# A change to a kernel

A Trainium2 kernel in raw Bass. Each change is traced through the code before it is run; then its result is given, and at the end why.

## The inputs

From the reference program:

~~~python
kernel_name = 'mk_adaln_d1_jaxref_r8_7e6d00'
_drawn_inputs = setup_inputs
def setup_inputs(seed: int=0):
    np.random.seed(seed)
    _w = jnp.asarray
    def _L0_attn_setup():
        import jax, jax.numpy as jnp
        import numpy as np
        B, S, D = (8, 256, 128)
        EPS = 1e-07
        def _loc_weights(steps):
            idx = jnp.arange(steps)
            location = jnp.abs(idx[None, :] - idx[:, None]).astype(jnp.float32)
            lw = 1.0 / (location + EPS) * (location != 0).astype(jnp.float32)
            return lw
        key = jax.random.key(seed)
        kx, kw = jax.random.split(key)
        x = jax.random.normal(kx, (B, S, D), dtype=jnp.float32)
        limit = float(np.sqrt(6.0 / (D + D)))
        W = jax.random.uniform(kw, (D, D), dtype=jnp.float32, minval=-limit, maxval=limit)
        b = jnp.zeros((D,), dtype=jnp.float32)
        return {'x': x, 'W': W, 'b': b}
    _L0_attn_in = _L0_attn_setup()
    def _L0_ffn_setup():
        import jax, jax.numpy as jnp
        import numpy as np
        D_MODEL, D_FF, N_EXPERTS, TOP_K = (128, 512, 8, 2)
        BATCH, SEQ = (2, 256)
        key = jax.random.key(seed)
        ks = jax.random.split(key, 10)
        s = 0.02
        return {'x': jax.random.normal(ks[0], (BATCH, SEQ, D_MODEL), jnp.float32), 'Wg': jax.random.normal(ks[1], (D_MODEL, N_EXPERTS), jnp.float32) * s, 'W1': jax.random.normal(ks[2], (N_EXPERTS, D_MODEL, D_FF), jnp.float32) * s, 'b1': jnp.zeros((N_EXPERTS, D_FF), jnp.float32), 'W2': jax.random.normal(ks[3], (N_EXPERTS, D_FF, D_MODEL), jnp.float32) * s, 'b2': jnp.zeros((N_EXPERTS, D_MODEL), jnp.float32), 'Ws1': jax.random.normal(ks[4], (D_MODEL, D_FF), jnp.float32) * s, 'bs1': jnp.zeros((D_FF,), jnp.float32), 'Ws2': jax.random.normal(ks[5], (D_FF, D_MODEL), jnp.float32) * s, 'bs2': jnp.zeros((D_MODEL,), jnp.float32)}
    _L0_ffn_in = _L0_ffn_setup()
    _L0_c = _w((lambda *s: np.random.randn(*s).astype(np.float32) * 0.05)(8, 128))
    _L0_wmod = _w((lambda *s: np.random.randn(*s).astype(np.float32) * 0.05)(128, 6 * 128) * 128 ** (-0.5))
    _d = {'L0_attn_x': _L0_attn_in['x'], 'L0_attn_W': _L0_attn_in['W'], 'L0_attn_b': _L0_attn_in['b'], 'L0_ffn_Wg': _L0_ffn_in['Wg'], 'L0_ffn_W1': _L0_ffn_in['W1'], 'L0_ffn_b1': _L0_ffn_in['b1'], 'L0_ffn_W2': _L0_ffn_in['W2'], 'L0_ffn_b2': _L0_ffn_in['b2'], 'L0_ffn_Ws1': _L0_ffn_in['Ws1'], 'L0_ffn_bs1': _L0_ffn_in['bs1'], 'L0_ffn_Ws2': _L0_ffn_in['Ws2'], 'L0_ffn_bs2': _L0_ffn_in['bs2'], 'L0_c': _L0_c, 'L0_wmod': _L0_wmod}
    _x0 = _d['L0_attn_x']
    _d['L0_attn_x'] = jax.random.normal(jax.random.fold_in(jax.random.key(seed), 1), (8, 1024, 128), dtype=_x0.dtype)
    del _x0
    return _d
def setup_inputs(seed=0):
    import zlib
    import numpy as np
    out = dict(_drawn_inputs(seed))
    spreads = {'L0_attn_b': (0.0, 0.8),
     'L0_ffn_b1': (0.0, 0.8),
     'L0_ffn_b2': (0.0, 0.462),
     'L0_ffn_bs1': (0.0, 0.8),
     'L0_ffn_bs2': (0.0, 0.336)}
    factors = {'L0_attn_W': 8.0,
     'L0_ffn_Wg': 2.872,
     'L0_ffn_W1': 5.207,
     'L0_ffn_W2': 4.073,
     'L0_ffn_Ws1': 3.706,
     'L0_ffn_Ws2': 2.849}
    for name, (base, spread) in spreads.items():
        noise = np.random.default_rng([zlib.crc32(name.encode()), seed]).standard_normal(out[name].shape)
        drawn = base * np.exp(spread * noise) if base else spread * noise
        out[name] = jnp.asarray(drawn.astype(out[name].dtype))
    for name, factor in factors.items():
        out[name] = (out[name] * factor).astype(out[name].dtype)
    return out
~~~

## The kernel

This version passes the check below. Parts that the changes do not touch are left out, as marked.

~~~python
from contextlib import ExitStack
import numpy as np
import concourse.bass as bass
from concourse import mybir
F32 = mybir.dt.float32
F32R = mybir.dt.float32r
I32 = mybir.dt.int32
U32 = mybir.dt.uint32
ALU = mybir.AluOpType
ACT = mybir.ActivationFunctionType
AX = mybir.AxisListType
P = 128
B, S, D = 8, 1024, 128
G = S // P
T = B * S
E, F = 8, 512
# ... lines 17 to 20 left out
SMALL = 256
K = TILE // P
# ... lines 23 to 27 left out
SPARE = E * REGION
# ... lines 29 to 34 left out
EPS_ATT = 1e-7
# ... lines 36 to 41 left out
AHEAD = 2 + (B - 2) // 2
# ... lines 43 to 55 left out
class Chain:
    def __init__(self, eng, sem, start):
        self.eng, self.sem, self.start, self.n = eng, sem, start, 0
    def __call__(self, ins, wait=True):
        ins.then_inc(self.sem, 1)
        self.n += 1
        if wait:
            self.eng.wait_ge(self.sem, self.now())
    def now(self):
        return self.start + self.n
def adaln_moe(nc, x, c_t, wmod, w_att, b_att, wg, packs, out):
    with ExitStack() as ctx:
        def sb(name, shape, dt=F32):
            return ctx.enter_context(nc.sbuf_tensor(name, shape, dt))
        def ps(name, shape):
            return ctx.enter_context(nc.psum_tensor(name, shape, F32))
        def sem(name):
            return ctx.enter_context(nc.semaphore(name))
# ... lines 74 to 80 stand in the diff
        minus_half = sb("minus_half", [P, B * G])
        expert_no = sb("expert_no", [P, G, E])
# ... lines 83 to 94 left out
        mod = sb("mod", [P, B, 5, D])
# ... lines 96 to 102 left out
        shift = sb("shift", [P, B * G])
        stats2 = sb("stats2", [P, G, 6])
# ... lines 105 to 115 stand in the diff
        normal = [a.rearrange("p (g d) -> p g d", g=G) for a in
                  (w_ring[:, PACK:PACK + NORMAL], w_ring[:, PACK + NORMAL:PACK + 2 * NORMAL], rows_all[:, 0:NORMAL])]
        work = sb("work", [P, 4 * S + 2 * G * ROW])
        prob = work[:, 0:4 * S].rearrange("p (t s) -> p t s", t=4)
        att_gate = work[:, 4 * S:5 * S].rearrange("p (b d) -> p b d", b=B)
        silu_b = work[:, 5 * S:6 * S].rearrange("p (b q) -> p b q", b=B)
        h_hi, h_lo, q_hi, q_lo = ([sb(f"{n}{i}", [D, S], F32R) for i in range(2)] for n in ("h_hi", "h_lo", "q_hi", "q_lo"))
        watt_hi = sb("watt_hi", [D, D], F32R)
        watt_lo = sb("watt_lo", [D, D], F32R)
        den = sb("den", [P, G])
        rden = sb("rden", [P, G])
        row_1 = sb("row_1", [P, G, ROW])
        last_1 = work[:, 4 * S:4 * S + G * ROW].rearrange("p (g r) -> p g r", g=G)
        last_2 = work[:, 4 * S + G * ROW:4 * S + 2 * G * ROW].rearrange("p (g r) -> p g r", g=G)
# ... lines 130 to 164 left out
        rows_1, rows_2 = (row_1, last_1), (row_2, last_2)
# ... lines 166 to 175 left out
        score = ps("score", [P, 4, 512])
        value = ps("value", [P, 3, 512])
# ... lines 178 to 185 stand in the diff
        shared_loaded = sem("shared_loaded")
        const_ready = sem("const_ready")
# ... lines 188 to 193 left out
        last_step = sem("last_step")
# ... lines 195 to 203 left out
        ln1_pool_step = sem("ln1_pool_step")
        ln1_rstd = sem("ln1_rstd")
# ... lines 206 to 211 stand in the diff
        h_hi_ready = sem("h_hi_ready")
        h_split = sem("h_split")
# ... lines 214 to 217 left out
        qt_ready = sem("qt_ready")
        score_ready = sem("score_ready")
# ... lines 220 to 226 stand in the diff
        rden_ready = sem("rden_ready")
        ln2_step = sem("ln2_step")
        ln2_moments = sem("ln2_moments")
        ln2_pool_step = sem("ln2_pool_step")
        ln2_rstd = sem("ln2_rstd")
        ln2_xhat = sem("ln2_xhat")
        ln2_mod_step = sem("ln2_mod_step")
        ln2_h = sem("ln2_h")
        second_rows = sem("second_rows")
        last_second = sem("last_second")
        h2t_ps_ready = sem("h2t_ps_ready")
# ... lines 238 to 245 left out
        rank_used = sem("rank_used")
        carried = sem("carried")
        slots_ready = sem("slots_ready")
        scattered = [sem(f"scattered{i}") for i in range(2)]
# ... lines 250 to 285 left out
        def wait(eng, on, count):
            if not isinstance(count, int) or count > 0:
                eng.wait_ge(on, count)
        def exists(b):
            return not isinstance(b, int) or 0 <= b < B
# ... lines 291 to 293 left out
        def wait_alone(eng, *waits):
            for on, v in waits:
                wait(eng, on, v)
                if not isinstance(v, int):
                    eng.sem_inc(places_passed, 1)
        @block.sync
        def _(sp):
# ... lines 301 to 315 left out
            for e in range(E):
                at = sp.value_load(pad_at[0:1, e:e + 1], min_val=0, max_val=SPARE - SMALL)
# ... lines 318 to 323 left out
            for par in range(2):
                sp.wait_ge(scattered[par], 16 * 2 * G * B // 2)
# ... lines 326 to 345 left out
            def store(i):
                b, half = fin_parts[i]
                sp.wait_ge(fin_ready, i + 1)
                at = slice(0, G) if half is None else slice(half * K, half * K + K)
                sp.dma_start(out_v[b, :, at.start * D:at.stop * D],
                             res[:, b * G + at.start:b * G + at.stop, :].rearrange("p g d -> p (g d)")).then_inc(stored, 16)
# ... lines 352 to 360 left out
        def _(pool):
            def rstd_1(b0, b1):
                pool.wait_ge(ln1_moments, b1)
                rs = rstd[:, b0 * G:b1 * G]
                nc.gpsimd.tensor_scalar(rs, moments[:, b0 * G:b1 * G, 1], EPS_LN, None, ALU.add).then_inc(ln1_pool_step, b1 - b0)
                pool.wait_ge(ln1_pool_step, b1)
                nc.gpsimd.tensor_tensor(rs, rs, minus_half[:, 0:(b1 - b0) * G], ALU.pow).then_inc(ln1_rstd, b1 - b0)
            step = Chain(pool, const_step, 0)
            nc.gpsimd.iota(lw_mask[:, :].rearrange("p (g q) -> p g q", q=P), pattern=[[1, 2 * G - 1], [G, P]],
# ... lines 370 to 381 stand in the diff
            step(nc.gpsimd.memset(ones[:, :], 1.0), wait=False)
            for rows in normal:
                step(nc.gpsimd.memset(rows[:, :, D:D + 1], 1.0), wait=False)
            pool.wait_ge(const_step, step.now())
            rstd_1(0, 1)
            step(nc.gpsimd.memset(carry[:, :], 0.0), wait=False)
            step(nc.gpsimd.memset(sums[:, :, :, :], 0.0), wait=False)
            for sums_of in prefix:
                step(nc.gpsimd.memset(sums_of[:, 0:G // 2, :], 0.0), wait=False)
            step(nc.gpsimd.iota(expert_no[:, :, :], pattern=[[0, G], [1, E]], base=0, channel_multiplier=0,
                                allow_small_or_imprecise_dtypes=True), wait=False)
            step(nc.gpsimd.iota(token_no[:, :], pattern=[[1, G]], base=0, channel_multiplier=G,
                                allow_small_or_imprecise_dtypes=True), wait=False)
            step(nc.gpsimd.iota(region_at[:, :], pattern=[[REGION, E]], base=0, channel_multiplier=0,
                                allow_small_or_imprecise_dtypes=True), wait=False)
            step(nc.gpsimd.iota(tile_no[:, :, :], pattern=[[1, LARGE_TILES], [0, E]], base=0, channel_multiplier=0,
                                allow_small_or_imprecise_dtypes=True), wait=False)
            step(nc.gpsimd.iota(pad_rows[:, :, D:D + 1].bitcast(I32), pattern=[[0, SMALL // P]], base=NOWHERE, channel_multiplier=0))
            nc.gpsimd.tensor_copy(carry[0:1, :], region_at[0:1, :]).then_inc(const_ready, 1)
            def modulation(b0, b1, start):
                pool.wait_ge(mod_evac, 2 * b1)
                step = Chain(pool, mod_step, start)
                for at in (0, 2):
                    shift_, scale = (mod[:, b0:b1, at + i, :] for i in range(2))
                    gate = att_gate[:, b0:b1, :] if at == 0 else mod[:, b0:b1, 4, :]
                    sz = half_sign[:, b0:b1, :]
                    step(nc.gpsimd.tensor_scalar(scale, scale, 1.0, None, ALU.add), wait=False)
                    step(nc.gpsimd.tensor_scalar(sz, gate, 0.0, -0.5, ALU.is_ge, ALU.add))
                    step(nc.gpsimd.tensor_tensor(gate, gate, sz, ALU.mult))
                    step(nc.gpsimd.tensor_scalar(gate, gate, 0.125, 4.0, ALU.max, ALU.mult))
                    step(nc.gpsimd.tensor_tensor(gate, gate, sz, ALU.mult))
                    if at == 0:
                        step(nc.gpsimd.tensor_tensor(scale, scale, gate, ALU.mult), wait=False)
                        step(nc.gpsimd.tensor_tensor(shift_, shift_, gate, ALU.mult))
                return start + step.n
            def add_shift(b):
                pool.wait_ge(ln1_xhat, b + 1)
# ... lines 419 to 438 stand in the diff
                                             (rows_1, rows_2)[k][b % 2][:, g, :], None).then_inc(scattered[b % 2], 16)
# ... lines 440 to 486 stand in the diff
                par, n = pos % RING, FRONT + CYCLE * i + pos
                if rows_of(pos) == TILE:
# ... lines 489 to 504 left out
        def _(act):
# ... lines 506 to 511 left out
            nc.scalar.activation(silu[:, :], c_sb[:, :], ACT.Exp, scale=-1.0).then_inc(silu_exp, 1)
            act.wait_ge(distance_ready, 1)
            nc.scalar.activation(lw[:, :], lw_mask[:, :], ACT.Abs).then_inc(distance_abs, 1)
            def modulation(n0, n1):
                for n in range(n0, n1):
                    act.wait_ge(mod_ps_ready, n + 1)
                    if n % 2 == 0:
                        nc.scalar.activation(att_gate[:, n // 2, :], value[:, n % 3, 2 * D:3 * D], ACT.Copy)
                        nc.scalar.activation(mod[:, n // 2, 0:2, :].rearrange("p m d -> p (m d)"),
                                             value[:, n % 3, 0:2 * D], ACT.Copy).then_inc(mod_evac, 1)
                    else:
                        nc.scalar.activation(mod[:, n // 2, 2:5, :].rearrange("p m d -> p (m d)"),
                                             value[:, n % 3, 0:3 * D], ACT.Copy).then_inc(mod_evac, 1)
# ... lines 525 to 531 stand in the diff
                                               scale=rstd[:, at:at + 1], bias=shift[:, at:at + 1])
                if g1 == G:
                    ins.then_inc(ln1_xhat, 1)
            def transposed(b, par, half, bank=misc[:, :]):
                wait_alone(act, (ht_ps_ready, 2 * b + half + 1))
                at = slice(half * 512, half * 512 + 512)
                nc.scalar.activation(h_f[half], bank, ACT.Identity,
                                     scale=mod_col[:, 2, bass.ds(b, 1)], bias=mod_col[:, 0, bass.ds(b, 1)]).then_inc(ht_ready, 1)
                act.wait_ge(ht_ready, 2 * b + half + 1)
                nc.scalar.activation(h_hi[par][:, at], h_f[half], ACT.Copy).then_inc(h_hi_ready, 1)
# ... lines 542 to 545 left out
            def weights(b, t):
                act.wait_ge(score_used, G * b + t + 1)
                nc.scalar.activation(prob[:, t % 4, :], prob[:, t % 4, :], ACT.Tanh).then_inc(tanh_done, 1)
                act.wait_ge(tanh_done, G * b + t + 1)
                nc.scalar.activation(prob[:, t % 4, :], prob[:, t % 4, :], ACT.Exp).then_inc(exp_done, 1)
            def second_copy(b):
                act.wait_ge(ln2_h, b + 1)
                nc.scalar.activation(rows_2[b % 2][:, :, 0:D], rows_1[b % 2][:, :, 0:D], ACT.Copy).then_inc(second_rows, 1)
            def stage_h2t(b, half, bank=misc[:, :]):
                act.wait_ge(h2t_ps_ready, 2 * b + half + 1)
                nc.scalar.activation(h2_t[:, b * S + half * 512:b * S + half * 512 + 512], bank, ACT.Identity,
                                     scale=mod_col[:, 3, b:b + 1], bias=mod_col[:, 1, b:b + 1]).then_inc(h2t_staged, 1)
            def gap_exponent(b):
                act.wait_ge(gap_ready, b + 1)
                nc.scalar.activation(gap_e[:, :], gap[:, :], ACT.Exp).then_inc(gap_exp, 1)
            def batch(b, par):
# ... lines 562 to 568 left out
                if exists(b - 2):
                    gap_exponent(b - 2)
# ... lines 571 to 575 left out
                if exists(b + 1):
                    transposed(b + 1, 1 - par, 1)
                weights(b, 2)
                if exists(b + 1):
# ... lines 580 to 583 left out
                if exists(b + 1):
                    queries(b + 1, 1 - par, 1)
                for part in ahead_2[1:2]:
                    normalise(b + 2, *part)
# ... lines 588 to 601 stand in the diff
                if b == 0:
                    normalise(b + 2)
# ... lines 604 to 614 left out
            def split_x(n, par, src):
                wait(act, up_ready, HALVES * (n - 1))
                rows = src.shape[-1]
                nc.scalar.activation(xt_hi[par][:, 0:rows], src, ACT.Copy).then_inc(x_hi_ready, 1)
# ... lines 619 to 628 left out
            def shared_rows(n):
                return h2_t[:, n * TILE:(n + 1) * TILE]
            act.wait_ge(shared_loaded, 16)
# ... lines 632 to 646 stand in the diff
            split_x(4, 0, shared_rows(4))
            relu(3, w_shared, 1)
            split_x(5, 1, shared_rows(5))
            gap_exponent(B - 1)
            act.wait_ge(h2t_staged, 2 * B)
            for n in range(4, FRONT):
                if 5 < n + 1 < FRONT:
                    split_x(n + 1, (n + 1) % 2, shared_rows(n + 1))
# ... lines 655 to 659 left out
            def expert_x(i, pos):
                act.wait_ge(xt_ps_ready, CYCLE * i + pos + 1)
                split_x(FRONT + CYCLE * i + pos, pos % 2, xt_ps[:, 0:rows_of(pos)])
# ... lines 663 to 695 left out
        def _(dve):
# ... lines 697 to 709 left out
            def shift_1(b0, b1):
                dve.wait_ge(ln1_rstd, b1)
                nc.vector.scalar_tensor_tensor(out=shift[:, b0 * G:b1 * G], in0=moments[:, b0 * G:b1 * G, 0], scalar=-1.0,
                                               in1=rstd[:, b0 * G:b1 * G], op0=ALU.mult, op1=ALU.mult).then_inc(ln1_ready, b1 - b0)
            def moments_2(b):
                moments_of(b, stats2, moments2, ln2_step, ln2_moments, (att_added, b + 1))
# ... lines 716 to 721 left out
            nc.vector.tensor_copy(silu_b[:, :, :], silu[:, :].rearrange("p (b o) -> p b o", o=1).to_broadcast([P, B, P])).then_inc(silu_ready, 1)
# ... lines 723 to 729 left out
            lw_chain(nc.vector.tensor_scalar(lw[:, :], lw[:, :], EPS_ATT, None, ALU.add))
            def location_weights(t):
                at = slice((G - 1 - t) * P, (G - t) * P)
                lw_chain(nc.vector.reciprocal(lw[:, at], lw[:, at]))
                lw_chain(nc.vector.scalar_tensor_tensor(out=lw[:, at], in0=lw_mask[:, at], scalar=0.0, in1=lw[:, at], op0=ALU.not_equal, op1=ALU.mult))
            def split_h(b, par, half):
                at = slice(half * 512, half * 512 + 512)
                dve.wait_ge(h_hi_ready, 2 * b + half + 1)
                nc.vector.tensor_tensor(h_lo[par][:, at], h_f[half], h_hi[par][:, at].bitcast(F32), ALU.subtract).then_inc(h_split, 1)
            def split_q(b, par, half, bank=misc[:, :]):
                at = slice(half * 512, half * 512 + 512)
                dve.wait_ge(q_hi_ready, 2 * b + half + 1)
                nc.vector.scalar_tensor_tensor(out=q_lo[par][:, at], in0=bank, scalar=batt_sb[:, 0:1], in1=q_hi[par][:, at].bitcast(F32),
                                               op0=ALU.add, op1=ALU.subtract).then_inc(qt_ready, 1)
            half_w = lw[:, (G - 1) * P:(G - 1) * P + S // 2], lw[:, (G - 1) * P + S // 2:(G - 1) * P + S]
            lw_chain(nc.vector.reciprocal(half_w[0], half_w[0]))
            dve.wait_ge(watt_hi_ready, 1)
            nc.vector.tensor_tensor(watt_lo[:, :], watt_sb[:, :], watt_hi[:, :].bitcast(F32), ALU.subtract).then_inc(watt_split, 1)
# ... lines 748 to 750 left out
            for half in range(2):
                split_q(0, 0, half, score[:, 2 + half, :])
# ... lines 753 to 764 stand in the diff
                ins.then_inc(ln2_xhat, 1)
            def weigh(b, t):
                if isinstance(b, int) and b == 0 and t > 0:
                    location_weights(t)
                dve.wait_ge(score_ready, G * b + t + 1)
                wait(dve, value_step, G * b + t - 3)
# ... lines 771 to 799 stand in the diff
                nc.vector.tensor_copy(logits[:, :, :].rearrange("p g e -> p (g e)"), misc[:, 0:G * E]).then_inc(logits_ready, 1)
                wait_alone(dve, (logits_ready, b + 1))
# ... lines 802 to 808 left out
                nc.vector.tensor_tensor(gap[:, :], top_v[:, :, 1], top_v[:, :, 0], ALU.subtract).then_inc(gap_ready, 1)
                return step
            def count_chosen(b, step):
                dve.wait_ge(route_step, step.now())
                step(nc.vector.tensor_copy(top_f[:, :, :], top_i[:, :, :]))
                step(nc.vector.tensor_tensor(hot_1[:, :, :], expert_no[:, :, :], top_f[:, :, 0:1].to_broadcast([P, G, E]), ALU.is_equal), wait=False)
                step(nc.vector.tensor_tensor(hot_2[:, :, :], expert_no[:, :, :], top_f[:, :, 1:2].to_broadcast([P, G, E]), ALU.is_equal))
                own = slice(G // 2, G // 2 + G)
                step(nc.vector.tensor_tensor(prefix[0][:, own, :], hot_1[:, :, :], hot_2[:, :, :], ALU.add))
                wait(dve, rank_ps_ready, b)
                for i in range(3):
                    to, by = prefix[1 - i % 2] if i < 2 else prefix[2], slice(G // 2 - 2 ** i, G // 2 + G - 2 ** i)
                    ins = nc.vector.tensor_tensor(to[:, own, :], prefix[i % 2][:, own, :], prefix[i % 2][:, by, :], ALU.add)
# ... lines 822 to 825 left out
            def take_ranks(b):
                dve.wait_ge(rank_ps_ready, b + 1)
                rank = misc[:, 0:E].rearrange("p (o e) -> p o e", o=1).to_broadcast([P, G, E])
                nc.vector.tensor_tensor(place[:, :, :], earlier[:, 0:G, :], rank, ALU.add).then_inc(rank_used, 1)
                nc.vector.tensor_tensor(carry[:, :], carry[:, :], earlier[:, G, :], ALU.add).then_inc(carried, 1)
            def assign(b):
                first_rows, other_rows = rows_1[b % 2], rows_2[b % 2]
                step = Chain(dve, route_step, ROUTE * b + CHOOSE)
                dve.wait_ge(rank_used, b + 1)
                dve.wait_ge(carried, b + 1)
                step(nc.vector.tensor_tensor(hot_1[:, :, :], hot_1[:, :, :], place[:, :, :], ALU.mult), wait=False)
                step(nc.vector.tensor_tensor(hot_2[:, :, :], hot_2[:, :, :], place[:, :, :], ALU.mult))
                step(nc.vector.tensor_reduce(slot_f[:, 0, :], hot_1[:, :, :], AX.X, ALU.add), wait=False)
                step(nc.vector.tensor_reduce(slot_f[:, 1, :], hot_2[:, :, :], AX.X, ALU.add))
                dve.wait_ge(gap_exp, b + 1)
                step(nc.vector.tensor_scalar(gap_1[:, :], gap_e[:, :], 1.0, None, ALU.add))
                step(nc.vector.reciprocal(w_first[:, :], gap_1[:, :]))
                step(nc.vector.tensor_tensor(w_second[:, :], w_first[:, :], gap_e[:, :], ALU.mult))
                dve.wait_ge(ln2_h, b + 1)
                step(nc.vector.tensor_copy(slot[b % 2][:, :, :], slot_f[:, :, :]), wait=False)
                step(nc.vector.tensor_copy(first_rows[:, :, D + 1], w_first[:, :]), wait=False)
                step(nc.vector.tensor_copy(other_rows[:, :, D + 1], w_second[:, :]), wait=False)
                step(nc.vector.tensor_copy(first_rows[:, :, D].bitcast(I32), token_no[:, :]), wait=False)
                step(nc.vector.tensor_scalar(other_rows[:, :, D].bitcast(I32), token_no[:, :], float(T), None, ALU.add))
                nc.vector.tensor_scalar(token_no[:, :], token_no[:, :], float(S), None, ALU.add).then_inc(slots_ready, 1)
                dve.wait_ge(slots_ready, b + 1)
                assert CHOOSE + step.n == ROUTE, step.n
            def split_x(n, par, src):
                dve.wait_ge(x_hi_ready, n + 1)
                rows = src.shape[-1]
                nc.vector.tensor_tensor(xt_lo[par][:, 0:rows], src, xt_hi[par][:, 0:rows].bitcast(F32), ALU.subtract).then_inc(x_split, 1)
            def split_w(m, par, w):
                dve.wait_ge(w_hi_ready, m + 1)
                nc.vector.tensor_tensor(w1_lo[par], w[:, 0:F], w1_hi[par].bitcast(F32), ALU.subtract).then_inc(w_split, 1)
            def batch(b, par):
                weigh(b, 0)
                if exists(b - 2):
# ... lines 863 to 865 left out
                if b == 1:
                    moments_1(AHEAD)
                    shift_1(3, AHEAD)
                weigh(b, 1)
                if exists(b - 2):
# ... lines 871 to 904 stand in the diff
                    moments_1(AHEAD + 2)
# ... lines 906 to 932 stand in the diff
                step(nc.vector.tensor_tensor(last_xhat[:, :, :], last_xhat[:, :, :], scale, ALU.mult))
                nc.vector.tensor_tensor(last_1[:, :, 0:D], last_xhat[:, :, :], shift_, ALU.add).then_inc(ln2_h, 1)
                nc.vector.tensor_tensor(last_2[:, :, 0:D], last_xhat[:, :, :], shift_, ALU.add).then_inc(last_second, 1)
            batches(dve, batch)
            def shared(n):
                par, half = n % 2, n % 2
                dve.wait_ge(down_ready, n + 1)
                step = Chain(dve, y_step, 2 * n)
                bias = w_shared[:, B2_AT:PACK].rearrange("p (o d) -> p o d", o=1).to_broadcast([P, K, D])
                step(nc.vector.tensor_tensor(tile_y[par][:, :, :], yacc[par].rearrange("p (k d) -> p k d", k=K), bias, ALU.add))
                gate = mod[:, n // 2:n // 2 + 1, 4, :].to_broadcast([P, K, D])
                step(nc.vector.tensor_tensor(tile_y[par][:, :, :], tile_y[par][:, :, :], gate, ALU.mult))
                r = res[:, (n // 2) * G + K * half:(n // 2) * G + K * half + K, :]
# ... lines 946 to 955 stand in the diff
            split_x(3, 1, shared_rows(3))
            last_rows()
            count_chosen(B - 1, choose(B - 1))
            split_x(4, 0, shared_rows(4))
            shared(1)
            take_ranks(B - 1)
            shared(2)
            dve.wait_ge(total_ps_ready, 1)
            step = Chain(dve, table_step, 0)
            step(nc.vector.tensor_tensor(count[:, :], misc[:, 0:E], region_at[:, :], ALU.subtract))
            nc.vector.tensor_tensor(pad_at[:, :], count[:, :], region_at[:, :], ALU.add).then_inc(counted, 1)
            assign(B - 1)
            split_x(5, 1, shared_rows(5))
            shared(3)
            own, before_ = slice(E // 2, E // 2 + E), slice(E // 2 - 1, E // 2 + E - 1)
            def tiles_up_to(kind, rows, size, rounding):
# ... lines 972 to 974 left out
                step(nc.vector.tensor_copy(sum_of[0][:, own], tiles_i[:, :]))
# ... lines 976 to 994 left out
            step(nc.vector.tensor_scalar(ends[:, own], ends[:, own], float(LARGE_TILES), None, ALU.min), wait=False)
# ... lines 996 to 999 left out
            step(nc.vector.scalar_tensor_tensor(out=row_at[:, 0:E], in0=rest[:, :], scalar=float(TILE), in1=region_at[:, :],
                                                op0=ALU.mult, op1=ALU.add), wait=False)
# ... lines 1002 to 1091 left out
            def add_last_shared(i):
# ... lines 1093 to 1100 left out
                nc.vector.tensor_tensor(z1, yacc[(i + 2) % RING].rearrange("p (k d) -> p k d", k=K), gate, ALU.mult).then_inc(y_evac, 1)
# ... lines 1102 to 1123 left out
        def _(pe):
# ... lines 1125 to 1141 left out
            def transpose_h(b, half, bank=misc):
# ... lines 1143 to 1145 left out
                if exists(b - 3):
                    pe.wait_ge(rank_used if half else logits_ready, b - 2)
                misc_rows(normal[b % 3], half, bank).then_inc(ht_ps_ready, 1)
# ... lines 1149 to 1153 left out
            def queries(b, par, half, bank=misc):
                pe.wait_ge(h_split, 2 * b + 1 + half)
                if bank is misc:
                    pe.wait_ge(ht_ready if not half else qt_ready, 2 * b + 2 - half)
                at = slice(half * 512, half * 512 + 512)
                product(bank[:, :], (watt_hi[:, :], watt_lo[:, :]), (h_hi[par][:, at], h_lo[par][:, at])).then_inc(qt_ps_ready, 1)
            def scores(b, par, t):
                if t == 0:
                    pe.wait_ge(qt_ready, 2 * b + 2)
                wait(pe, score_used, G * b + t - 1)
                keys = slice(t * P, (t + 1) * P)
                for half in range(2):
                    at = slice(half * 512, half * 512 + 512)
# ... lines 1167 to 1173 stand in the diff
                    c0 = (s % 3) * (D + 1)
                    ins = nc.tensor.matmul(value[:, s // 3, c0:c0 + D + 1], prob[:, t % 4, s * P:(s + 1) * P], normal[b % 3][:, t, :],
                                           start=(t == 0 and s % 3 == 0), stop=(t == G - 1), skip_group_check=True)
                ins.then_inc(value_step, 1)
            def transpose_h2(b, half, bank=misc, rows=xhat2):
                pe.wait_ge(ln2_xhat, b + 1)
                if half and bank is misc:
                    pe.wait_ge(h2t_staged, 2 * b + 1)
                misc_rows(rows, half, bank).then_inc(h2t_ps_ready, 1)
            def gate_logits(b):
                pe.wait_ge(h2t_staged, 2 * b + 2)
                for g in range(G):
                    ins = nc.tensor.matmul(misc[:, g * E:(g + 1) * E], h2_t[:, b * S + g * P:b * S + (g + 1) * P], wg_sb[:, :], start=True, stop=True)
                ins.then_inc(logits_ps_ready, 1)
            def ranks(b):
                pe.wait_ge(chosen_ready, b + 1)
                nc.tensor.matmul(misc[:, 0:E], before[:, :], earlier[:, G, :], start=True, stop=False)
                nc.tensor.matmul(misc[:, 0:E], ones[:, :], carry[:, :], start=False, stop=True).then_inc(rank_ps_ready, 1)
            def batch(b, par):
                scores(b, par, 0)
                if exists(b - 1):
# ... lines 1195 to 1200 left out
                if exists(b - 1):
                    values(b - 1, 1 - par, G - 1)
                if exists(b - 2):
                    if exists(b + 1):
                        pe.wait_ge(ht_ready, 2 * b + 3)
                    ranks(b - 2)
# ... lines 1207 to 1212 left out
                if exists(b + 1):
# ... lines 1214 to 1218 left out
                if exists(b + 1):
                    queries(b + 1, 1 - par, 0)
                scores(b, par, 4)
                values(b, par, 1)
# ... lines 1223 to 1243 stand in the diff
            modulation(0, 4)
            pe.wait_ge(watt_split, 1)
# ... lines 1246 to 1250 left out
            def up(n, m, x_par, w_par, rows=TILE, first=False):
                pe.wait_ge(w_split, m + 1)
                pe.wait_ge(x_split, n + 1)
                for c in range(C):
                    if not first and c % PART == 0:
                        pe.wait_ge(hidden_ready, HALVES * (n - 1) + c // PART + 1)
                    at = slice(c * P, (c + 1) * P)
                    ins = product(score[:, c, 0:rows], (w1_hi[w_par][:, at], w1_lo[w_par][:, at]),
# ... lines 1259 to 1276 left out
            def shared_up(n):
                up(n, 0, n % 2, 0, first=(n == 0))
# ... lines 1279 to 1286 stand in the diff
            pe.wait_ge(rank_used, B - 1)
            transpose_h2(B - 1, 0, misc, last_xhat)
            transpose_h2(B - 1, 1, xt_ps, last_xhat)
            shared_up(2)
            gate_logits(B - 1)
            shared_up(3)
            shared_down(2)
            ranks(B - 1)
# ... lines 1295 to 1366 left out
~~~

## The check

Each version is built for the chip and then run in the instruction-level simulator with its race detector on. The run must end, and the outputs must be finite and agree with the reference within bounds. A version can fail by a data race, a semaphore race, a deadlock, NaN or inf, wrong values, a read of memory that it has not written, or a refusal by the build. The simulator fills memory that was never written with NaN and refuses most reads of bytes that still belong to an earlier tile. The race detector takes semaphore waits and drains, with what follows from them, as order. Queue order serves between TensorE's matmuls and transposes, except in the row-tile case below; on another engine it does not order a compute instruction's write after an earlier compute instruction's read, whatever the distance. It also counts as data races, when nothing orders them, two engines on one PSUM bank and 32-partition quadrant, reads included; two matmuls from different row tiles of one tiling mode into one bank and quadrant; and two Pool instructions in which different Q7 cores both read or both write the same 16 partitions, the cores being counted from each operand's start partition. A wait on an engine's compute instruction covers its earlier compute instructions. Most reads of SBUF or PSUM bytes last written under another tensor's name are refused, padding included.

## Change 1, to the kernel above

~~~diff
--- before.py
+++ after.py
@@ -74,7 +74,6 @@
         rows_x = nc.dram_tensor("rows_x", [X_ROWS, ROW], F32).ap()
         rows_z = nc.dram_tensor("rows_z", [Z_ROWS, D], F32).ap()
         ident = sb("ident", [P, P])
-        offdiag = sb("offdiag", [P, P])
         before = sb("before", [P, P])
         ones = sb("ones", [P, P])
         lw = sb("lw", [P, (2 * G - 1) * P])
@@ -105,11 +104,11 @@
         moments2 = sb("moments2", [P, G, 2])
         rstd2 = sb("rstd2", [P, G])
         NORMAL, ROWS = G * (D + 1), G * ROW
-        rows_all = sb("rows_all", [P, NORMAL + S + ROWS + S])
+        rows_all = sb("rows_all", [P, NORMAL + S + ROWS + NORMAL])
         last_xhat = rows_all[:, 0:S].rearrange("p (g d) -> p g d", g=G)
         xhat2 = rows_all[:, NORMAL:NORMAL + S].rearrange("p (g d) -> p g d", g=G)
         row_2 = rows_all[:, NORMAL + S:NORMAL + S + ROWS].rearrange("p (g r) -> p g r", g=G)
-        attended = rows_all[:, NORMAL + S + ROWS:NORMAL + S + ROWS + S].rearrange("p (g d) -> p g d", g=G)
+        others = rows_all[:, NORMAL + S + ROWS:NORMAL + S + ROWS + NORMAL].rearrange("p (g d) -> p g d", g=G)
         w_exp = [w_ring[:, i * PACK:(i + 1) * PACK] for i in range(RING)]
         w_exp += [rows_all[:, i * PACK:(i + 1) * PACK] for i in range(CYCLE - RING)]
         half_sign = xhat2
@@ -178,8 +177,6 @@
         misc = ps("misc", [P, 512])
         yacc = [value[:, 0, :], value[:, 1, :], misc[:, :]]
         xt_ps = value[:, 2, :]
-        def value_at(s):
-            return value[:, s // 3, (s % 3) * (D + 1):(s % 3) * (D + 1) + D]
         cond_loaded = sem("cond_loaded")
         small_loaded = sem("small_loaded")
         x_in = [sem(f"x_in{i}") for i in range(3)]
@@ -206,6 +203,7 @@
         ln1_ready = sem("ln1_ready")
         ln1_xhat = sem("ln1_xhat")
         shift_added = sem("shift_added")
+        att_scaled = sem("att_scaled")
         att_added = sem("att_added")
         ht_ps_ready = sem("ht_ps_ready")
         ht_ready = sem("ht_ready")
@@ -220,7 +218,6 @@
         score_used = sem("score_used")
         tanh_done = sem("tanh_done")
         exp_done = sem("exp_done")
-        prob_ready = sem("prob_ready")
         value_step = sem("value_step")
         value_used = sem("value_used")
         att_step = sem("att_step")
@@ -370,12 +367,9 @@
                            base=-(G - 1), channel_multiplier=-G, allow_small_or_imprecise_dtypes=True).then_inc(distance_ready, 1)
             step(nc.gpsimd.memset(minus_half[:, :], -0.5), wait=False)
             step(nc.gpsimd.memset(ident[:, :], 0.0), wait=False)
-            step(nc.gpsimd.memset(offdiag[:, :], 1.0), wait=False)
             step(nc.gpsimd.memset(before[:, :], 1.0), wait=False)
             step(nc.gpsimd.memset(pad_rows[:, :, :], 0.0))
             step(nc.gpsimd.affine_select(out=ident[:, :], in_=ident[:, :], compare_op=ALU.not_equal, fill=1.0,
-                                         base=0, pattern=[[-1, P]], channel_multiplier=1), wait=False)
-            step(nc.gpsimd.affine_select(out=offdiag[:, :], in_=offdiag[:, :], compare_op=ALU.not_equal, fill=0.0,
                                          base=0, pattern=[[-1, P]], channel_multiplier=1), wait=False)
             step(nc.gpsimd.affine_select(out=before[:, :], in_=before[:, :], compare_op=ALU.is_gt, fill=0.0,
                                          base=0, pattern=[[1, P]], channel_multiplier=-1), wait=False)
@@ -419,20 +413,20 @@
                 r = res[:, b * G:b * G + G, :]
                 nc.gpsimd.tensor_tensor(r, r, mod[:, b:b + 1, 0, :].to_broadcast([P, G, D]), ALU.add).then_inc(shift_added, 1)
             def rstd_2(b):
-                wait_alone(pool, (ln2_moments, b + 1))
+                pool.wait_ge(ln2_moments, b + 1)
                 nc.gpsimd.tensor_scalar(rstd2[:, :], moments2[:, :, 1], EPS_LN, None, ALU.add).then_inc(ln2_pool_step, 1)
                 pool.wait_ge(ln2_pool_step, b + 1)
                 nc.gpsimd.tensor_tensor(rstd2[:, :], rstd2[:, :], minus_half[:, 0:G], ALU.pow).then_inc(ln2_rstd, 1)
             def expert_rows(b):
                 pool.wait_ge(ln2_xhat, b + 1)
-                pool.wait_ge(h2t_ps_ready, 2 * b + 2)
                 wait(pool, scattered[b % 2], 16 * 2 * G * (b // 2))
                 wait(pool, second_rows, b - 1)
                 scale = mod[:, b:b + 1, 3, :].to_broadcast([P, G, D])
                 shift_ = mod[:, b:b + 1, 2, :].to_broadcast([P, G, D])
-                nc.gpsimd.tensor_tensor(xhat2[:, :, :], xhat2[:, :, :], scale, ALU.mult).then_inc(ln2_mod_step, 1)
+                to = rows_1[b % 2][:, :, 0:D]
+                nc.gpsimd.tensor_tensor(to, xhat2[:, :, :], scale, ALU.mult).then_inc(ln2_mod_step, 1)
                 pool.wait_ge(ln2_mod_step, b + 1)
-                nc.gpsimd.tensor_tensor(rows_1[b % 2][:, :, 0:D], xhat2[:, :, :], shift_, ALU.add).then_inc(ln2_h, 1)
+                nc.gpsimd.tensor_tensor(to, to, shift_, ALU.add).then_inc(ln2_h, 1)
             def scatter(b, m):
                 k, g = m // G, m % G
                 nc.gpsimd.indirect_dma_start(rows_x[:, :], bass.IndirectOffsetOnAxis(ap=slot[b % 2][:, k, g:g + 1], axis=0),
@@ -440,47 +434,46 @@
             def scatter_step(b, m, at):
                 pool.wait_ge(score_used, at + 1)
                 scatter(b, m)
-                if b % 2:
-                    pool.wait_ge(prob_ready, at)
                 scatter(b, m + 1)
-            LATE = 3
+            SOON = 3
             def batch(b, par):
-                if exists(b - 2):
-                    expert_rows(b - 2)
                 if b == 0:
                     rstd_1(2, 3)
                     modulation(2, B, done)
                     rstd_1(3, AHEAD)
-                if exists(b + 1):
-                    add_shift(b + 1)
-                if exists(b - 3):
-                    for i in range(LATE):
-                        scatter_step(b - 3, 2 * (G - LATE + i), G * b + 1 + i)
-                if exists(b - 1):
-                    rstd_2(b - 1)
+                    add_shift(1)
                 if b == 1:
                     rstd_1(AHEAD, B)
+                if exists(b - 3):
+                    for i in range(SOON, G):
+                        if 2 * i == G:
+                            pool.wait_ge(second_rows, b - 2)
+                        scatter_step(b - 3, 2 * i, G * b + (i - SOON) * 3 // (G - SOON))
                 if exists(b - 2):
-                    wait_alone(pool, (slots_ready, b - 1))
-                    for i in range(G - LATE):
-                        if 2 * i == G:
-                            wait_alone(pool, (second_rows, b - 1))
-                        scatter_step(b - 2, 2 * i, G * b + LATE + i)
+                    pool.wait_ge(slots_ready, b - 1)
+                    for i in range(SOON):
+                        scatter_step(b - 2, 2 * i, G * b + 3 + i)
+                if 0 < b < B - 1:
+                    add_shift(b + 1)
+                    rstd_2(b - 1)
+                    expert_rows(b - 1)
+                if b == B - 1:
+                    rstd_2(b - 1)
+                    scatter_step(b - 2, 2 * SOON, G * b + 6)
             rstd_1(1, 2)
             done = modulation(0, 1, 0)
             add_shift(0)
             done = modulation(1, 2, done)
             batches(pool, batch)
-            expert_rows(B - 2)
-            for i in range(LATE):
-                scatter(B - 3, 2 * (G - LATE + i))
-                scatter(B - 3, 2 * (G - LATE + i) + 1)
+            pool.wait_ge(second_rows, B - 2)
+            for m in range(G, 2 * G):
+                scatter(B - 3, m)
             rstd_2(B - 1)
             for b, second, copies in ((B - 2, second_rows, B - 1), (B - 1, last_second, 1)):
-                wait_alone(pool, (slots_ready, b + 1))
+                pool.wait_ge(slots_ready, b + 1)
                 for m in range(G):
                     scatter(b, m)
-                wait_alone(pool, (second, copies))
+                pool.wait_ge(second, copies)
                 for m in range(G, 2 * G):
                     scatter(b, m)
             def send(i, pos, paced=True):
@@ -525,7 +518,7 @@
             def normalise(b, g0=0, g1=G):
                 if g0 == 0:
                     act.wait_ge(ln1_ready, b + 1)
-                    wait(act, value_step, G * (b - 2))
+                    wait(act, value_used, b - 2)
                 for g in range(g0, g1):
                     at = b * G + g
                     ins = nc.scalar.activation(normal[b % 3][:, g, 0:D], res[:, at, :], ACT.Identity,
@@ -588,14 +581,18 @@
                 weights(b, 4)
                 if exists(b - 2):
                     second_copy(b - 2)
+                if b == B - 1:
+                    stage_h2t(b - 1, 0)
                 weights(b, 5)
                 if exists(b - 1):
-                    stage_h2t(b - 1, 0)
+                    stage_h2t(b - 1, 1 if b == B - 1 else 0)
                 for part in ahead_2[2:3]:
                     normalise(b + 2, *part)
                 weights(b, 6)
-                if exists(b - 1):
+                if exists(b - 1) and b < B - 1:
                     stage_h2t(b - 1, 1)
+                if b == B - 1:
+                    second_copy(b - 1)
                 for part in ahead_2[3:4]:
                     normalise(b + 2, *part)
                 weights(b, 7)
@@ -632,15 +629,14 @@
             act.wait_ge(h2t_staged, 2 * B - 2)
             split_w(0, w_shared)
             split_x(0, 0, shared_rows(0))
+            gap_exponent(B - 2)
             act.wait_ge(score_ready, G * B)
             split_x(1, 1, shared_rows(1))
-            gap_exponent(B - 2)
             act.wait_ge(value_step, G * B)
             relu(0, w_shared, 0)
             split_x(2, 0, shared_rows(2))
             relu(1, w_shared, 1)
             split_x(3, 1, shared_rows(3))
-            second_copy(B - 2)
             stage_h2t(B - 1, 0)
             stage_h2t(B - 1, 1, xt_ps)
             relu(2, w_shared, 0)
@@ -753,12 +749,12 @@
             at = slice((G - 1) * P, (G - 1) * P + S)
             lw_chain(nc.vector.scalar_tensor_tensor(out=lw[:, at], in0=lw_mask[:, at], scalar=0.0, in1=lw[:, at], op0=ALU.not_equal, op1=ALU.mult))
             dve.wait_ge(const_ready, 1)
-            nc.vector.memset(den[:, :], 0.0)
             shift_1(1, 2)
             def normalise_2(b, to=xhat2):
                 dve.wait_ge(ln2_rstd, b + 1)
                 if to is xhat2:
                     wait(dve, ln2_h, b)
+                    wait(dve, h2t_ps_ready, 2 * b)
                 for g in range(G):
                     ins = nc.vector.tensor_scalar(to[:, g, :], res[:, bass.ds(b * G + g, 1), :].rearrange("p o d -> p (o d)"),
                                                   moments2[:, g, 0:1], rstd2[:, g:g + 1], ALU.subtract, ALU.mult)
@@ -771,29 +767,28 @@
                 at = (G - 1 - t) * P
                 nc.vector.tensor_tensor(prob[:, t % 4, :].rearrange("p (h n) -> p h n", h=2), score[:, 2 * (t % 2):2 * (t % 2) + 2, :],
                                         lw[:, at:at + S].rearrange("p (h n) -> p h n", h=2), ALU.mult).then_inc(score_used, 1)
-            def clear_diagonal(b, t):
-                dve.wait_ge(exp_done, G * b + t + 1)
-                own = prob[:, t % 4, t * P:(t + 1) * P]
-                nc.vector.tensor_tensor(own, own, offdiag[:, :], ALU.mult).then_inc(prob_ready, 1)
             def attend(b):
                 dve.wait_ge(value_step, G * b + G)
-                step = Chain(dve, att_step, b)
                 for i in range(3):
                     n = min(3, G - 3 * i)
-                    col = value[:, i, 0:n * (D + 1)].rearrange("p (s d) -> p s d", d=D + 1)[:, :, D]
-                    ins = nc.vector.tensor_scalar(den[:, 3 * i:3 * i + n], col, EPS_ATT, None, ALU.add)
-                step(ins)
+                    sums_of = value[:, i, 0:n * (D + 1)].rearrange("p (s d) -> p s d", d=D + 1)
+                    ins = nc.vector.tensor_tensor(others[:, 3 * i:3 * i + n, :], sums_of, normal[b % 3][:, 3 * i:3 * i + n, :], ALU.subtract)
+                ins.then_inc(value_used, 1)
+            def scale_attended(b):
+                dve.wait_ge(value_used, b + 1)
+                step = Chain(dve, att_step, b)
+                step(nc.vector.tensor_scalar(den[:, :], others[:, :, D], EPS_ATT, None, ALU.add))
                 nc.vector.reciprocal(rden[:, :], den[:, :]).then_inc(rden_ready, 1)
                 dve.wait_ge(rden_ready, b + 1)
+                for g in range(G):
+                    ins = nc.vector.scalar_tensor_tensor(out=others[:, g, 0:D], in0=others[:, g, 0:D], scalar=rden[:, g:g + 1], in1=mod[:, b, 1, :],
+                                                         op0=ALU.mult, op1=ALU.mult)
+                ins.then_inc(att_scaled, 1)
+            def add_attended(b):
+                dve.wait_ge(att_scaled, b + 1)
                 dve.wait_ge(shift_added, b + 1)
-                for g in range(G):
-                    ins = nc.vector.scalar_tensor_tensor(out=attended[:, g, :], in0=value_at(g), scalar=rden[:, g:g + 1], in1=mod[:, b, 1, :],
-                                                         op0=ALU.mult, op1=ALU.mult)
-                ins.then_inc(value_used, 1)
-            def add_attended(b):
-                dve.wait_ge(value_used, b + 1)
                 r = res[:, b * G:b * G + G, :]
-                nc.vector.tensor_tensor(r, r, attended[:, :, :], ALU.add).then_inc(att_added, 1)
+                nc.vector.tensor_tensor(r, r, others[:, :, 0:D], ALU.add).then_inc(att_added, 1)
             def choose(b):
                 dve.wait_ge(logits_ps_ready, b + 1)
                 step = Chain(dve, route_step, ROUTE * b)
@@ -871,34 +866,35 @@
                     take_ranks(b - 2)
                 if exists(b - 1):
                     attend(b - 1)
-                clear_diagonal(b, 0)
                 weigh(b, 2)
+                if exists(b - 1):
+                    scale_attended(b - 1)
                 if exists(b + 1):
                     split_h(b + 1, 1 - par, 0)
-                clear_diagonal(b, 1)
                 weigh(b, 3)
                 if exists(b + 1):
                     split_h(b + 1, 1 - par, 1)
-                if exists(b - 1):
-                    add_attended(b - 1)
-                    moments_2(b - 1)
+                if exists(b - 2):
+                    assign(b - 2)
                 if exists(b + 1):
                     split_q(b + 1, 1 - par, 0)
                 if b == 0:
                     moments_1(3)
                 if b == 1:
                     moments_1(AHEAD + 1)
-                clear_diagonal(b, 2)
                 weigh(b, 4)
-                if exists(b - 2):
-                    assign(b - 2)
+                if exists(b - 1):
+                    add_attended(b - 1)
+                    moments_2(b - 1)
                 if exists(b + 1):
                     split_q(b + 1, 1 - par, 1)
-                clear_diagonal(b, 3)
+                if b == B - 1:
+                    normalise_2(b - 1)
                 weigh(b, 5)
-                clear_diagonal(b, 4)
-                if exists(b - 1):
+                if 0 < b < B - 1:
                     normalise_2(b - 1)
+                if b == B - 1:
+                    rows_before_last()
                 if b == 0:
                     moments_1(4)
                 if b == 1:
@@ -906,27 +902,35 @@
                 if b == 0:
                     shift_1(2, 3)
                 weigh(b, 6)
-                clear_diagonal(b, 5)
                 weigh(b, 7)
-                clear_diagonal(b, 6)
                 if b == 1:
                     shift_1(AHEAD, B)
-                clear_diagonal(b, G - 1)
                 if not exists(b + 1):
                     split_w(0, 0, w_shared)
                     split_x(0, 0, shared_rows(0))
-                    split_x(1, 1, shared_rows(1))
                 if exists(b - 1):
                     route_chain[b - 1] = choose(b - 1)
             route_chain = {}
             def shared_rows(n):
                 return h2_t[:, n * TILE:(n + 1) * TILE]
+            def rows_before_last():
+                b = B - 2
+                dve.wait_ge(ln2_xhat, b + 1)
+                dve.wait_ge(scattered[b % 2], 16 * 2 * G * (b // 2))
+                dve.wait_ge(second_rows, b - 1)
+                step = Chain(dve, last_step, 0)
+                to = rows_1[b % 2][:, :, 0:D]
+                scale = mod[:, b:b + 1, 3, :].to_broadcast([P, G, D])
+                shift_ = mod[:, b:b + 1, 2, :].to_broadcast([P, G, D])
+                step(nc.vector.tensor_tensor(to, xhat2[:, :, :], scale, ALU.mult))
+                dve.wait_ge(ln2_h, b)
+                nc.vector.tensor_tensor(to, to, shift_, ALU.add).then_inc(ln2_h, 1)
             def last_rows():
                 dve.wait_ge(ln2_xhat, B)
                 dve.wait_ge(h2t_ps_ready, 2 * B)
                 dve.wait_ge(score_ready, G * B)
                 dve.wait_ge(scattered[1], 16 * 2 * G * (B // 2 - 1))
-                step = Chain(dve, last_step, 0)
+                step = Chain(dve, last_step, 1)
                 scale = mod[:, B - 1:B, 3, :].to_broadcast([P, G, D])
                 shift_ = mod[:, B - 1:B, 2, :].to_broadcast([P, G, D])
                 dve.wait_ge(ln2_h, B - 1)
@@ -946,10 +950,12 @@
                 nc.vector.tensor_tensor(r, r, tile_y[par][:, :, :], ALU.add).then_inc(y_evac, 1)
             count_chosen(B - 2, route_chain[B - 2])
             attend(B - 1)
+            split_x(1, 1, shared_rows(1))
+            take_ranks(B - 2)
+            assign(B - 2)
+            scale_attended(B - 1)
             add_attended(B - 1)
             moments_2(B - 1)
-            take_ranks(B - 2)
-            assign(B - 2)
             normalise_2(B - 1, last_xhat)
             split_x(2, 0, shared_rows(2))
             shared(0)
@@ -1167,7 +1173,7 @@
                     ins = product(score[:, 2 * (t % 2) + half, :], (h_hi[par][:, keys], h_lo[par][:, keys]), (q_hi[par][:, at], q_lo[par][:, at]))
                 ins.then_inc(score_ready, 1)
             def values(b, par, t):
-                pe.wait_ge(prob_ready, G * b + t + 1)
+                pe.wait_ge(exp_done, G * b + t + 1)
                 if t == 0:
                     wait(pe, value_used, b)
                 for s in range(G):
@@ -1223,21 +1229,25 @@
                 if exists(b + 1):
                     queries(b + 1, 1 - par, 1)
                 scores(b, par, 5)
+                if b == B - 1:
+                    pe.wait_ge(rank_used, b - 1)
+                    transpose_h2(b - 1, 0)
                 values(b, par, 2)
+                if b == B - 1:
+                    transpose_h2(b - 1, 1)
                 scores(b, par, 6)
                 values(b, par, 3)
-                if exists(b - 1):
-                    if exists(b + 1):
-                        pe.wait_ge(qt_ready, 2 * b + 4)
-                    else:
-                        pe.wait_ge(rank_used, b - 1)
+                if 0 < b < B - 1:
+                    pe.wait_ge(qt_ready, 2 * b + 4)
                     transpose_h2(b - 1, 0)
+                elif b == B - 1:
+                    gate_logits(b - 1)
                 values(b, par, 4)
-                if exists(b - 1):
+                if 0 < b < B - 1:
                     transpose_h2(b - 1, 1)
                 scores(b, par, 7)
                 values(b, par, 5)
-                if exists(b - 1):
+                if 0 < b < B - 1:
                     gate_logits(b - 1)
             for half in range(2):
                 transpose_h(0, half, score[:, half, :])
@@ -1279,8 +1289,8 @@
             def shared_down(n):
                 down(n, w_shared, n % 2, first=(n < 2))
             shared_up(0)
+            ranks(B - 2)
             shared_up(1)
-            ranks(B - 2)
             pe.wait_ge(value_used, B)
             shared_down(0)
             shared_down(1)
~~~

### Trace

1. Inventory, in diff order.
 - `offdiag`, its memset and its affine_select go.
 - `rows_all` grows from 4120 to 4128 columns. `attended` becomes `others`, [P, 8, 129].
 - `value_at` and semaphore `prob_ready` go. `att_scaled` arrives.
 - Pool: `rstd_2` and the scatter waits become plain waits. `expert_rows` writes `rows_1` directly and drops its `h2t_ps_ready` wait. `batch` is reordered, as is the tail.
 - ACT: `normalise` waits on `value_used`. `stage_h2t`, `second_copy` and `gap_exponent` move near batch 7.
 - DVE: `clear_diagonal` goes. `attend` splits into `attend` and `scale_attended`. `normalise_2` gains an `h2t_ps_ready` wait. `rows_before_last` is new. `assign`, `add_attended` and `moments_2` move. The memset of `den` goes.
 - PE: `values` waits on `exp_done`. `transpose_h2`, `gate_logits` and `ranks` move.

2. Does the arithmetic survive without the mask? On the diagonal `lw` is multiplied by `lw_mask != 0`, which is 0, so the score is 0, tanh gives 0 and exp gives 1. The value product then holds exactly one extra copy of the row's own `normal`, and its ones column holds one extra 1. `attend` subtracts `normal[b % 3][:, 3*i:3*i+n, :]`, all 129 columns. For i = 0, 1, 2, n is 3, 3, 2, covering groups 0 to 7. `den` is then column D plus EPS_ATT. Apart from rounding the result is the same. Each instruction has one PSUM input and one SBUF input, which is legal.

3. Is `normal` overwritten before `attend` reads it? `normalise(b)` reuses the buffer of b-3. It now waits for `value_used >= b-2`, which `attend(b-3)` supplies. For b = 3 that is 1, from `attend(0)`. This holds inside the loop. `attend(7)` reads `normal[1]`, inside `w_ring`. The SP load that later overwrites it lies in left-out lines and cannot be judged.

4. `scale_attended(b)` reads `mod[:, b, 1, :]`, which Pool wrote, and its `shift_added` wait moved to `add_attended`. What orders the read? DVE batch 1 runs `shift_1(3, AHEAD)` before `attend(0)`, and that waits for `ln1_rstd >= 5`. Pool's `rstd_1(3, AHEAD)` follows `modulation(2, B, done)` in its batch 0. A wait on a Pool instruction covers the earlier ones, so the read is ordered.

5. `others` is rewritten by `attend(b)` after `add_attended(b-1)` read it. `moments_2(b-1)` is given `(att_added, b)` to wait on, which comes in between. `den` is protected by `rden_ready` and `rden` by `att_scaled`. The removed `den` memset matters to nobody, since all 8 columns are written before the reciprocal.

6. Pool batch 0: `rstd_1(2, 3)`, `modulation(2, 8)`, `rstd_1(3, 5)`, `add_shift(1)`. AHEAD = 2 + 6 // 2 = 5. `rstd_1(3, 5)` waits for `ln1_moments >= 5`, and DVE batch 0 issues `moments_1(3)` and `moments_1(4)`. DVE's `shift_1(2, 3)` needs only `ln1_rstd` 3, which comes first on Pool. Batch 0 gets through.

7. Pool batch 1. The order is now `if b == 1: rstd_1(AHEAD, B)`, then the scatter branches (b-3 and b-2 do not exist), then `add_shift(2)`, `rstd_2(0)`, `expert_rows(0)`. The first begins with `pool.wait_ge(ln1_moments, b1)`, b1 = 8. Before the change, `rstd_2(b - 1)` stood ahead of this call. Who brings `ln1_moments` to 8? The printed calls in DVE batch 1 are `moments_1(AHEAD)` = 5 before `weigh(1, 1)`, `moments_1(AHEAD + 1)` = 6 before `weigh(1, 4)`, and `moments_1(AHEAD + 2)` = 7 after `weigh(1, 5)`. The count of 8 needs moments of batch 7, the last of these.

8. What precedes `moments_1(7)` on DVE? Directly after `weigh(b, 5)` comes `if 0 < b < B - 1: normalise_2(b - 1)`, true for b = 1. It opens with `dve.wait_ge(ln2_rstd, b + 1)` for its own b = 0, so `ln2_rstd >= 1`. The only increment of `ln2_rstd` is in `rstd_2`, and Pool's first `rstd_2(0)` stands behind the wait of step 7. Pool waits for DVE's `moments_1(7)`, and DVE waits for Pool's `rstd_2(0)`. Neither queue can pass its wait.

9. Can the cycle be broken from elsewhere? The body of `moments_1` is left out, but `rstd_1(0, 1)`, `(1, 2)`, `(2, 3)`, `(3, 5)` show one count per batch. `shift_1(5, 8)` also comes after `weigh(1, 7)`. Batch 1 must be traced with integer b, as `b == 1` is a Python test. No other engine increments `ln2_rstd`. The cycle is closed on every schedule.

10. Remaining places, briefly. `expert_rows` now leaves `xhat2` unmodified, so PE may transpose it concurrently; both only read. `normalise_2` waits for `h2t_ps_ready >= 2b` and `ln2_h >= b` before overwriting, which covers both readers. In batch 7, `rows_before_last` takes step 1 of `last_step` and `last_rows` starts its chain at 1, which agrees. These come after the stall.

11. Weighing. Nothing printed before batch 1 shows a race or an unwritten read, and the new reads in `attend(0)` are ordered. The moved `rstd_1(AHEAD, B)` crosses with `normalise_2(0)` ahead of `moments_1(AHEAD + 2)`. The forecast is a hang in batch 1, with Pool on `ln1_moments >= 8` and DVE on `ln2_rstd >= 1`. A later race on `normal[1]` against a left-out load is only possible, and ranks below.

Verdict before the run: it deadlocks (chance of passing: 4 in 100).

### Result

The version deadlocked.

~~~text
DeadlockException: Deadlock detected!
simulate(): machine quiescent with 60 timeline(s) still parked — deadlock:
  core 0 I-1830: parked on SemWait { wait: SyncWait { sync_type: semaphore, id: 156, ant_name: Some("h2t_ps_ready"), wait_mode: sem_ge_imm, wait_value: Some(1), wait_reg: None }, receive_overhead_ns: 8 }
  core 0 I-2850: parked on SemWait { wait: SyncWait { sync_type: semaphore, id: 150, ant_name: Some("ln2_rstd"), wait_mode: sem_ge_imm, wait_value: Some(1), wait_reg: None }, receive_overhead_ns: 7 }
[cut]
~~~

## Trying a fix

Steps 7 and 8 found it: `ln2_rstd` 1 is DVE's wait; `h2t_ps_ready` 1 is ACT behind it. The same slip recurs in batch 7: Pool awaits `score_used` 62 before `rstd_2(6)`, DVE needs `ln2_rstd` 7 before `weigh(7, 5)`. Both `rstd_2` calls must come earlier than those waits.

~~~diff
--- before.py
+++ after.py
@@ -443,6 +443,4 @@
                     rstd_1(3, AHEAD)
                     add_shift(1)
-                if b == 1:
-                    rstd_1(AHEAD, B)
                 if exists(b - 3):
                     for i in range(SOON, G):
@@ -453,4 +451,6 @@
                     pool.wait_ge(slots_ready, b - 1)
                     for i in range(SOON):
+                        if b == B - 1 and i == SOON - 1:
+                            rstd_2(b - 1)
                         scatter_step(b - 2, 2 * i, G * b + 3 + i)
                 if 0 < b < B - 1:
@@ -458,6 +458,7 @@
                     rstd_2(b - 1)
                     expert_rows(b - 1)
+                if b == 1:
+                    rstd_1(AHEAD, B)
                 if b == B - 1:
-                    rstd_2(b - 1)
                     scatter_step(b - 2, 2 * SOON, G * b + 6)
             rstd_1(1, 2)
~~~

In batch 1 Pool gives `ln2_rstd` 1 before it asks for `ln1_moments` 8, so DVE reaches `moments_1(7)`. In batch 7 `rstd_2(6)` follows only `score_used` 61, which `weigh(7, 4)` gives before `moments_2(6)`. No count or space changes. The risk is a race or reuse in left-out lines, such as the loads over `others` or `normal[1]`, which the stall hid. A pass is likelier than not. Chance of passing: 76 in 100.

The patched version passed the check.

The pass bears out that the printed calls, so ordered, close no cycle of waits and that the checker finds no race; on a chip it was not run. Neither hunk was tested alone, so the batch 7 one rests on the code. It is a cure. Pool gives up only an early place: in batch 7 the scatters of batch 5 with `m` = 4 and 5 now queue behind `rstd_2(6)` (those from `m` = 6 on already did), and in batch 1 `rstd_1(AHEAD, B)` queues behind `add_shift(2)`, `rstd_2(0)` and `expert_rows(0)`. By the printed code `rstd_1(AHEAD, B)` could also stand directly after `rstd_2(0)`, before `expert_rows(0)`.

## Why change 1 failed

The rule comes from the code: each engine passes its waits in order, so two queues hang when each waits for a count whose increment stands behind the other's wait. Before the change, `rstd_2(b - 1)` stood ahead of `rstd_1(AHEAD, B)` and of the batch's last scatter waits. A chip would hang too, as the Trainium skill's page "Debugging Trainium Hangs" lists unsatisfiable waits as a cause (not run).

The trace in hindsight. Steps 7 and 8 decided it, and they hold. Step 10 looked at batch 7 and missed the second cycle there, between Pool's wait for `score_used >= 62` and DVE's wait for `ln2_rstd >= 7`; by the code, moving `rstd_1(AHEAD, B)` alone would not have been enough. Step 1's 4120 and 4128 columns rest on the left-out value of ROW. Step 9 inferred one count per batch from the calls, since the body of `moments_1` is left out. Step 3 left the SP load over `normal[1]` open. The patch does not touch that buffer or its waits, and the patched version passed, so the checker finds no race there; this says nothing of a chip.

To carry over. When calls are reordered on one engine's queue, recount for each moved wait which increment meets it and what that increment's engine waits for first. A lookahead wait (here for the last batch's moments) must not move ahead of the step that releases its producer. After one cycle is found, recount the waits of the later batches for another that it hides, above all where a batch has branches of its own, as the last one has here.
